# A change to a kernel

A Trainium2 kernel in Tile for eight cores. Each change is traced through the code before it is run; then its result is given, and at the end why.

## The inputs

From the reference program:

~~~python
kernel_name = 'mk_macaron_d1_jaxref_r4_05bff1'
~~~

The reference program's inputs, by name, type and shape, before any split over the cores:

~~~text
L0_attn_x: bfloat16 [2, 2048, 256]
L0_attn_Wp: bfloat16 [256, 40]
L0_attn_bp: bfloat16 [40]
L0_attn_Wv: bfloat16 [256, 256]
L0_attn_Wo: bfloat16 [256, 256]
L0_ffn_attn_nw: bfloat16 [256]
L0_ffn_attn_nb: bfloat16 [256]
L0_ffn_wg: bfloat16 [256, 8]
L0_ffn_inter_w: bfloat16 [8, 256, 1024]
L0_ffn_inter_b: bfloat16 [8, 1024]
L0_ffn_output_w: bfloat16 [8, 1024, 256]
L0_ffn_output_b: bfloat16 [8, 256]
L0_ffn_res_inter_w: bfloat16 [256, 1024]
L0_ffn_res_inter_b: bfloat16 [1024]
L0_ffn_res_output_w: bfloat16 [1024, 256]
L0_ffn_res_output_b: bfloat16 [256]
L0_ffn_res_coef: bfloat16 [256, 2]
~~~

## The kernel

This version passes the check below. Parts that the changes do not touch are left out, as marked.

~~~python
import concourse.bass as bass
import concourse.tile as tile
from concourse import mybir
from concourse.replica_groups import get_cc_xor_peer_info
F32 = mybir.dt.float32
F16 = mybir.dt.float16
BF16 = mybir.dt.bfloat16
I32 = mybir.dt.int32
U32 = mybir.dt.uint32
ALU = mybir.AluOpType
ACT = mybir.ActivationFunctionType
AX = mybir.AxisListType
# ... lines 13 to 22 left out
class Kernel:
    def __init__(self, tc, ins, outs):
        self.tc, self.nc, self.ins, self.out = tc, tc.nc, ins, outs[0]
    def constants(self, cp):
# ... lines 27 to 31 left out
        self.wgc = cp.tile([128, 2, 10], BF16, name="wgc_bf")
        self.colb = cp.tile([128, 20], BF16, name="colb")
        def column(lo, n, name, eng):
            src = ins[name][:] if len(ins[name].shape) == 1 else ins[name][0, :]
            eng.dma_start(out=self.colb[:, lo:lo + n], in_=src.rearrange("(k p) -> p k", p=128))
# ... lines 37 to 39 left out
        nc.scalar.dma_start(out=self.wgc[:, :, 0:8], in_=ins["L0_ffn_wg"].rearrange("(k p) e -> p k e", p=128))
        column(2, 2, "L0_ffn_attn_nb", nc.sync)
        nc.scalar.dma_start(out=self.wgc[:, :, 8:10], in_=ins["L0_ffn_res_coef"].rearrange("(k p) e -> p k e", p=128))
# ... lines 43 to 50 left out
        def load_late(lo, hi):
            for t, src in late_loads[lo:hi]:
# ... lines 53 to 70 left out
        def tile(name, shape, dt=F32, fill=None):
            t = cp.tile(shape, dt, name=name)
            if fill is not None:
                nc.gpsimd.memset(t[:], fill)
            return t
        def select(name, dt, op):
            t = tile(name, [128, 128], dt)
            nc.gpsimd.affine_select(out=t[:], in_=ones[:], compare_op=op, fill=0.0, base=0, pattern=[[1, 128]], channel_multiplier=-1)
            return t
        def ramp(ap, step, n, base=0, mult=0):
            nc.gpsimd.iota(ap, pattern=[[step, n]], base=base, channel_multiplier=mult, allow_small_or_imprecise_dtypes=True)
        self.fill = cp.tile([128, 512], BF16, name="fill")
        nc.vector.memset(self.fill[:], 0.5)
        self.idb = select("idb", BF16, ALU.is_equal)
        self.half = tile("half", [128, 4], fill=-0.5)
        self.epsr = tile("epsr", [128, 2], fill=1e-5)
# ... lines 87 to 100 stand in the diff
        self.nrow = tile("nrow", [32, 130], F16)
# ... lines 102 to 145 stand in the diff
            nc.gpsimd.memset(self.row[32:33, :], 0.0)
# ... lines 147 to 153 stand in the diff
            self.upper16 = select("upper16", F16, ALU.is_gt)
        self.constants_late = constants_late
        def constants_attention():
            self.causal = select("causal", F16, ALU.is_ge)
            for d in range(5):
                nc.gpsimd.memset(wf[:, :, (1 << d):(2 << d)], sum(2.0 ** -k for k in range(d + 1, 6)) / 5.0)
            nc.gpsimd.memset(wf[:, :, 0:1], 0.0)
            for b in range(2):
                nc.gpsimd.memset(self.snd[b][:, :, :, 32:33], 1.0)
            nc.gpsimd.memset(self.kf[:, :, 0:1], 1.0)
            nc.gpsimd.memset(self.kt[:], 0.0)
            nc.gpsimd.memset(self.qt[:], 0.0)
        self.constants_attention = constants_attention
        def setup_routing():
            nc.vector.tensor_copy(self.cols[:, 4:20], self.colb[:, 4:20])
            nc.vector.tensor_copy(self.myrev[:], self.rev8[:, bass.ds(pid, 1)])
        self.setup_routing = setup_routing
        def setup_blocks():
            mp4 = tile("mp4", [32, 4])
            for b in range(2):
                nc.vector.tensor_scalar(out=mp4[:, 2 * b:2 * b + 2], in0=io32[:, bass.ds(pid * 2 + 16 * b, 2)], scalar1=jcol[:], scalar2=None, op0=ALU.is_gt)
            nc.vector.tensor_copy(self.mpre[:], mp4[:].unsqueeze(2).to_broadcast([32, 4, 128]))
        self.setup_blocks = setup_blocks
        def setup_wcol(ps):
            pw = ps.tile([128, 128], F16, name="pw", tag="sm")
            nc.tensor.transpose(pw[:], wf[:].rearrange("p a f -> p (a f)"), self.id16[:])
            nc.vector.tensor_copy(self.wcol[:], pw[:, 0:1])
        self.setup_wcol = setup_wcol
    def stat_tiles(self, sp):
        self.st = sp.tile([128, 4, 6], F32, name="st")
        self.mv = sp.tile([128, 4, 2], F32, name="mv")
        self.sq = sp.tile([128, 2, 4], F32, name="sq")
        self.rs = sp.tile([128, 2, 4], F32, name="rs")
        self.nms = sp.tile([128, 4], F32, name="nms")
        self.dum = sp.tile([128, 2], F32, name="dum")
    def bn(self, xt, i):
        self.nc.vector.bn_stats(out=self.st[:, i, :], in_=xt[:, i, :])
    def ag(self, i):
        self.nc.vector.bn_aggr(out=self.mv[:, i, :], in_=self.st[:, i, :])
    def eps(self, lo, hi, e):
        nc = self.nc
        nc.vector.tensor_scalar(out=self.sq[:, e, lo:hi], in0=self.mv[:, lo:hi, 1], scalar1=self.epsr[:, e:e + 1], scalar2=None, op0=ALU.add)
    def pow(self, lo, hi, e):
        self.nc.gpsimd.tensor_tensor(out=self.rs[:, e, lo:hi], in0=self.sq[:, e, lo:hi], in1=self.half[:, lo:hi], op=ALU.pow)
    def neg_mean(self, lo, hi, e):
        self.nc.vector.scalar_tensor_tensor(out=self.nms[:, lo:hi], in0=self.mv[:, lo:hi, 0], scalar=-1.0, in1=self.rs[:, e, lo:hi],
                                            op0=ALU.mult, op1=ALU.mult)
    def spin(self, n, cols=512):
        spun = self.pool.tile([128, 512], F32, name="spun", tag="ph", bufs=3)
        for _ in range(n):
            self.nc.tensor.matmul(spun[:, 0:cols], lhsT=self.fill[:, 0:128], rhs=self.fill[:, 0:cols], start=True, stop=True)
    def load_table(self, func):
        self.nc.scalar.activation(out=self.dum[:, 1:2], in_=self.dum[:, 0:1], func=func)
    def normed(self, z16, xt, i, e):
        self.nc.scalar.activation(out=z16[:, i, :], in_=xt[:, i, :], func=ACT.Identity, scale=self.rs[:, e, i:i + 1], bias=self.nms[:, i:i + 1])
    def send_z(self, cc, n, z16, i):
        zv = self.zall[n][:, :].rearrange("(b r i p) c -> b i p r c", b=2, r=8, p=128)
        return cc.remote_dma_broadcast_einops(zv[i // 2, i % 2], z16[:, i, :], remote_sem=self.sems[3 * n], repeat="R p c -> S p R c", exact_deps=True)
    def route(self, sp, cc, n, lg, lo, hi):
        nc = self.nc
        if lo == 0:
            self.lgs = sp.tile([128, 4, 10], F32, name="lgs")
            self.mx = sp.tile([128, 4, 2], F32, name="mx")
            self.oh = sp.tile([128, 4, 8], F32, name="oh")
            self.vme = sp.tile([128, 4], F32, name="vme")
            self.inc_v = 0
        t, T = slice(lo, hi), hi - lo
        lgs, oh = self.lgs[:, t, :], self.oh[:, t, :]
        rs_all = self.rs[:, 1, t].unsqueeze(2).to_broadcast([128, T, 10])
        if n == 0:
            nc.vector.tensor_tensor(out=lgs, in0=lg[:], in1=rs_all, op=ALU.mult)
# ... lines 225 to 231 stand in the diff
        nc.vector.tensor_reduce(out=self.vme[:, t], in_=oh, axis=AX.X, op=ALU.max)
        for b in range(lo // 2, hi // 2):
            self.inc_v += cc.remote_dma_broadcast_einops(self.vall[n][:, b, :, :], self.vme[:, 2 * b:2 * b + 2], remote_sem=self.sems[3 * n + 1],
                                                         repeat="R p f -> S p R f")
    def front(self, sp, pp, cc, xt):
# ... lines 237 to 289 stand in the diff
        s_z, s_v, s_y = self.sems[3 * n:3 * n + 3]
        zall, yall, vall = self.zall[n], self.yall[n], self.vall[n]
        mv, rs, nms, cols = self.mv, self.rs, self.nms, self.cols
        self.route(sp, cc, n, lg, 0 if n == 0 else 2, 4)
# ... lines 294 to 302 stand in the diff
        for i in range(4):
            for k in range(2):
                nc.tensor.transpose(zt[k][:, i * 128:(i + 1) * 128], z16[:, i, k * 128:(k + 1) * 128], self.id16[:])
            if n == 1 and i < 3:
                self.spin(1)
        at16 = sp.tile([128, 2, 512], F16, name="at16")
        def affine(dst, src, k, eng):
            if eng is nc.scalar:
                nc.scalar.activation(out=dst, in_=src, func=ACT.Identity, scale=cols[:, k:k + 1], bias=cols[:, 2 + k:3 + k])
            else:
                nc.vector.tensor_scalar(out=dst, in0=src, scalar1=cols[:, k:k + 1], scalar2=cols[:, 2 + k:3 + k], op0=ALU.mult, op1=ALU.add)
        self.spin(3)
        affine(at16[:, 0, :], zt[0][:], 0, nc.scalar)
# ... lines 316 to 320 left out
        hr = sp.tile([128, 8, 512], F16, name="hid")
        def res1(m):
            ph = pp.tile([128, 512], F32, name="ph", bufs=3)
            for k in range(2):
                nc.tensor.matmul(ph[:], lhsT=self.rw1[:, k, m * 128:(m + 1) * 128], rhs=at16[:, k, :], start=k == 0, stop=k == 1)
            nc.scalar.activation(out=hr[:, m, :], in_=ph[:], func=ACT.Gelu_apprx_tanh, bias=cols[:, 12 + m:13 + m])
        pos = []
        def res2(h):
            pos.append(pp.tile([128, 2, 256], F32, name="pr", tag="tr", bufs=2))
            for u in range(2):
                for k in range(8):
                    i = 2 * h + u
                    nc.tensor.matmul(pos[h][:, u, :], lhsT=hr[:, k, i * 128:(i + 1) * 128], rhs=self.rw2[:, k, :], start=k == 0, stop=k == 7)
# ... lines 334 to 350 stand in the diff
        nc.vector.tensor_scalar(out=g1[0:32, :], in0=self.io16[:], scalar1=pb[:, 0:1], scalar2=None, op0=ALU.is_ge)
        nc.vector.tensor_scalar(out=row[0:32, 128:129], in0=pb[:, 0:1], scalar1=-1.0, scalar2=None, op0=ALU.mult)
        nc.vector.tensor_copy(nrow[:, 128:129], pb[:, 0:1])
        nc.vector.tensor_scalar(out=g3[:], in0=self.io16[:], scalar1=pb[:, 1:2], scalar2=None, op0=ALU.is_ge)
        ct = sp.tile([128, 4], F32, name="ct")
        tok = sp.tile([128, 4], U32, name="tok")
        junk = sp.tile([128, 128], F16, name="junk")
        xe = sp.tile([128, 4, 256], F16, name="xe")
        sels = []
        for c in range(4):
            sel = pp.tile([128, 130], F32, name="sel", tag="tr" if c < 2 else "po", bufs=2)
            nc.tensor.matmul(sel[:], lhsT=g1[0:33, c * 128:(c + 1) * 128], rhs=row[0:33, :], start=True, stop=False)
            nc.tensor.matmul(sel[:], lhsT=g3[:, c * 128:(c + 1) * 128], rhs=nrow[:], start=False, stop=True)
            sels.append(sel)
        for c, sel in enumerate(sels):
            nc.vector.tensor_scalar(out=junk[:], in0=sel[:, 0:128], scalar1=sel[:, 128:129], scalar2=None,
                                    op0=ALU.is_le, op1=ALU.add, accum_out=ct[:, c:c + 1])
            nc.vector.tensor_tensor(out=tok[:, c:c + 1], in0=sel[:, 129:130], in1=ct[:, c:c + 1], op=ALU.add)
        cc.wait_inc(s_z, self.inc_z, acquire=[zall[:, :]])
        for c in range(4):
            nc.gpsimd.indirect_dma_start(out=xe[:, c, :], out_offset=None, in_=zall[:, :],
                                         in_offset=bass.IndirectOffsetOnAxis(ap=tok[:, c:c + 1], axis=0))
        if n == 0:
            self.load_late(3, 99)
        oha = sp.tile([128, 8, 32], F16, name="oha")
        nc.vector.tensor_tensor(out=oha[:], in0=vflat.unsqueeze(1).to_broadcast([128, 8, 32]),
                                in1=self.rev8[:].unsqueeze(2).to_broadcast([128, 8, 32]), op=ALU.is_equal)
        oho = sp.tile([128, 4, 8], F16, name="oho")
# ... lines 379 to 389 stand in the diff
            nc.tensor.matmul(pc[:, e:e + 1], lhsT=oha[:, e, :], rhs=self.ones16[:], start=True, stop=True)
        cnt = sp.tile([32, 8], F16, name="cnt")
        nc.vector.tensor_copy(cnt[:], pc[:])
        ae = sp.tile([128, 2, 512], F16, name="ae")
        he = sp.tile([128, 8, 512], F16, name="hide")
        ye = sp.tile([128, 4, 256], F16, name="ye")
        def load_half(h):
            for k in range(2):
                xt_ = pp.tile([128, 256], F16, name="xet", tag="tr", bufs=2)
                for u in range(2):
                    nc.tensor.transpose(xt_[:, u * 128:(u + 1) * 128], xe[:, 2 * h + u, k * 128:(k + 1) * 128], self.id16[:])
                affine(ae[:, k, h * 256:(h + 1) * 256], xt_[:], k, nc.scalar if k == 0 and h == 0 else nc.vector)
        def first(h, m):
            ph = pp.tile([128, 256], F32, name="pf", tag="ph", bufs=3)
            for k in range(2):
                nc.tensor.matmul(ph[:], lhsT=self.ew1[:, k, m * 128:(m + 1) * 128], rhs=ae[:, k, h * 256:(h + 1) * 256],
                                 start=k == 0, stop=k == 1)
            nc.scalar.activation(out=he[:, m, h * 256:(h + 1) * 256], in_=ph[:], func=ACT.Gelu_apprx_tanh, bias=cols[:, 4 + m:5 + m])
        yv = yall[:, :].rearrange("(r i p) c -> i p r c", i=4, p=128)
        inc_y = 0
        def send_y(po, c):
            nc.vector.tensor_tensor(out=ye[:, c, :], in0=po[:, c % 2, :], in1=self.eb2[:], op=ALU.add)
            return cc.remote_dma_broadcast_einops(yv[c], ye[:, c, :], remote_sem=s_y, repeat="R p c -> S p R c", exact_deps=True)
        pse = {}
        def seconds(h, k):
            if k == 0:
                pse[h] = pp.tile([128, 2, 256], F32, name="po", bufs=2)
            for u in range(2):
# ... lines 418 to 428 stand in the diff
        nc.vector.tensor_tensor(out=lsel[:], in0=pl[:], in1=oho[:], op=ALU.mult)
        loc = sp.tile([128, 4], F32, name="loc")
        nc.vector.tensor_reduce(out=loc[:], in_=lsel[:], axis=AX.X, op=ALU.add)
        sl = sp.tile([128, 4], F32, name="sl")
        nc.vector.tensor_scalar(out=sl[:], in0=vme[:], scalar1=-512.0, scalar2=4096.0, op0=ALU.mult, op1=ALU.add)
        slot = sp.tile([128, 4], U32, name="slot")
        nc.vector.scalar_tensor_tensor(out=slot[:], in0=loc[:], scalar=511.0, in1=sl[:], op0=ALU.min, op1=ALU.add)
        nc.vector.tensor_reduce(out=mx[:, :, 1], in_=lgs[:, :, 8:10], axis=AX.X, op=ALU.max)
        es = sp.tile([128, 4, 10], F32, name="es")
        nc.vector.tensor_tensor(out=es[:, :, 0:8], in0=lgs[:, :, 0:8], in1=mx8, op=ALU.subtract)
        nc.vector.tensor_tensor(out=es[:, :, 8:10], in0=lgs[:, :, 8:10], in1=mx[:, :, 1:2].to_broadcast([128, 4, 2]), op=ALU.subtract)
        bsc = sp.tile([128, 4, 2], F32, name="bsc")
        nc.vector.tensor_scalar(out=bsc[:, :, 0], in0=rs[:, 0, :], scalar1=0.5, scalar2=1.0, op0=ALU.mult, op1=ALU.add)
        nc.vector.scalar_tensor_tensor(out=bsc[:, :, 1], in0=mv[:, :, 0], scalar=-0.5, in1=rs[:, 0, :], op0=ALU.mult, op1=ALU.mult)
        base = sp.tile([128, 4, 256], F32, name="base")
        for i in range(4):
            nc.gpsimd.tensor_scalar(out=base[:, i, :], in0=xt[:, i, :], scalar1=bsc[:, i, 0:1], scalar2=bsc[:, i, 1:2], op0=ALU.mult, op1=ALU.add)
        for m in range(2, 18):
            if m == 5:
                load_half(1)
# ... lines 449 to 457 left out
        sm = sp.tile([128, 4, 2], F32, name="sms")
        nc.vector.tensor_reduce(out=sm[:, :, 0], in_=es[:, :, 0:8], axis=AX.X, op=ALU.add)
        nc.vector.tensor_reduce(out=sm[:, :, 1], in_=es[:, :, 8:10], axis=AX.X, op=ALU.add)
        nc.vector.reciprocal(sm[:], sm[:])
        hc0 = sp.tile([128, 4], F32, name="hc0")
        wm = sp.tile([128, 4], F32, name="wm")
        nc.vector.scalar_tensor_tensor(out=hc0[:], in0=es[:, :, 8], scalar=0.5, in1=sm[:, :, 1], op0=ALU.mult, op1=ALU.mult)
        nc.vector.scalar_tensor_tensor(out=wm[:], in0=es[:, :, 9], scalar=0.5, in1=sm[:, :, 1], op0=ALU.mult, op1=ALU.mult)
        nc.vector.tensor_tensor(out=wm[:], in0=wm[:], in1=sm[:, :, 0], op=ALU.mult)
        nc.vector.scalar_tensor_tensor(out=wm[:], in0=loc[:], scalar=512.0, in1=wm[:], op0=ALU.is_lt, op1=ALU.mult)
        for i in range(4):
            nc.vector.scalar_tensor_tensor(out=base[:, i, :], in0=self.rb2[:], scalar=hc0[:, i:i + 1], in1=base[:, i, :],
                                           op0=ALU.mult, op1=ALU.add)
        res2(0)
        if n == 0:
            self.setup_wcol(pp)
            self.setup_lead(sp, pp)
        res2(1)
        if n == 0:
# ... lines 477 to 489 stand in the diff
        self.wvc = sp.tile([128, 2, 256], F16, name="wvc")
        self.wpc = sp.tile([128, 2, 40], F16, name="wpc")
        for w, o, wc, n in ((self.wp, 256, self.wpc, 40), (self.wv, 0, self.wvc, 256)):
            for k in range(2):
                nc.tensor.matmul(pm[:, o:o + n], lhsT=self.ones256b[:], rhs=w[:, k, :], start=k == 0, stop=k == 1)
        pms = sp.tile([128, 296], F32, name="pms")
        nc.scalar.activation(out=pms[:], in_=pm[:, 0:296], func=ACT.Copy)
        for w, o, wc, n in ((self.wp, 256, self.wpc, 40), (self.wv, 0, self.wvc, 256)):
            nc.gpsimd.tensor_tensor(out=wc[:], in0=w[:], in1=pms[:, o:o + n].unsqueeze(1).to_broadcast([128, 2, n]), op=ALU.subtract)
    def lead_turn(self, sp, pp, i):
        nc = self.nc
        ht = pp.tile([128, 2, 128], F16, name="ht", tag="tr", bufs=2)
        for k in range(2):
            nc.tensor.transpose(ht[:, k, :], self.h16[:, i, k * 128:(k + 1) * 128], self.id16[:])
        hts = sp.tile([128, 2, 128], F16, name="hts", bufs=4)
        nc.scalar.activation(out=hts[:], in_=ht[:], func=ACT.Copy)
        return hts
    def lead_product(self, pp, hts, apart=False):
        nc = self.nc
        pv = pp.tile([128, 512], F32, name="pv", tag="ph", bufs=3)
        pa = pp.tile([128, 40], F32, name="pa", tag="sm")[:] if apart else pv[:, 256:296]
# ... lines 511 to 515 left out
    def lead_values(self, pv, i, eng):
# ... lines 517 to 520 left out
        else:
            nc.vector.tensor_scalar(out=out, in0=src, scalar1=rs, scalar2=None, op0=ALU.mult)
    def lead_paths(self, sp, pv, i):
        nc = self.nc
        lin = sp.tile([128, 40], F32, name="lin", bufs=2)
        nc.vector.scalar_tensor_tensor(out=lin[:], in0=pv[1], scalar=self.rs[:, 0, i:i + 1], in1=self.bp[:], op0=ALU.mult, op1=ALU.add)
        nc.scalar.activation(out=self.snd[i // 2][:, :, i % 2, 33:38], in_=lin[:].rearrange("p (h d) -> p h d", h=8), func=ACT.Tanh, scale=0.5)
    def exchange_heads(self, cc, b):
        part = self.rcv[:, 16 * b:16 * b + 16, :]
        s = self.sems[(6, 12)[b]]
        inc = cc.remote_dma_broadcast_einops(part.rearrange("p (r i) f -> p r (i f)", r=8), self.snd[b][:].rearrange("p s i f -> p s (i f)"),
                                             remote_sem=s, rearrange="R P S F -> S P R F")
        cc.wait_inc(s, inc, acquire=[part])
    def exchange_back(self, cc, b):
        s = self.sems[(7, 13)[b]]
        inc = cc.remote_dma_broadcast_einops(self.cr[b][:].rearrange("p r i d -> p r (i d)"),
                                             self.cs[:, 16 * b:16 * b + 16, :].rearrange("p (s i) d -> p s (i d)", s=8),
                                             remote_sem=s, rearrange="R P S F -> S P R F")
        cc.wait_inc(s, inc, acquire=[self.cr[b][:]])
    def turned_heads(self, sp, i, name):
        cta = sp.tile([128, 2, 4, 32], F16, name=name, bufs=2)
        self.nc.vector.tensor_copy(cta[:], self.cr[i // 2][:, :, i % 2, :].rearrange("p (k r) d -> p k r d", k=2))
        return cta
    def attend(self, sp, pp, ppool, cc):
        nc, kf, kt, qt, rcv, cs = self.nc, self.kf, self.kt, self.qt, self.rcv, self.cs
        offs = [0, 512, 1024, 896]
        def features(eng, lo, n):
            t = slice(lo, lo + n)
            for d in range(5):
                w = 1 << d
                eng.tensor_tensor(out=kf[:, t, w:2 * w], in0=kf[:, t, 0:w],
                                  in1=rcv[:, t, 33 + d:34 + d].to_broadcast([128, n, w]), op=ALU.mult)
# ... lines 553 to 557 left out
        def keys(t0, n, eng):
            eng.tensor_scalar(out=kt[0:32, t0:t0 + n, :], in0=qt[0:32, t0:t0 + n, :], scalar1=self.wcol[0:32, :], scalar2=0.0, op0=ALU.mult, op1=ALU.add)
# ... lines 560 to 573 left out
        for nb, (b, Q) in enumerate(self.order):
            chunks += [(nb, "a"), (nb, "b")] + [(nb, c) for c in range(0, 4 * Q, 2)]
        state, psum = {}, {}
        avs = pp.tile([128, 2, 4, 64], F32, name="av", bufs=1)
        def score(n):
# ... lines 579 to 582 left out
            def mm(dst, j, lo):
                nc.tensor.matmul(dst, lhsT=kt[:, j, :], rhs=qall[:, lo:512], start=True, stop=True)
            s = psum[n] = pp.tile([128, 2, 512], F32, name="s", bufs=3)
# ... lines 586 to 594 left out
        def exponent(n):
# ... lines 596 to 600 left out
            if c == "a":
                nc.scalar.activation(out=diag[:, 0:1024], in_=s[:].rearrange("p a q -> p (a q)"), func=ACT.Exp)
                for t in (0, 1, 3):
                    nc.vector.tensor_tensor(out=diag[:, offs[t]:offs[t] + 128], in0=diag[:, offs[t]:offs[t] + 128], in1=self.causal[:], op=ALU.mult)
            elif c == "b":
                nc.scalar.activation(out=diag[:, 1024:1280], in_=s[:, 0, 0:256], func=ACT.Exp)
                nc.vector.tensor_tensor(out=diag[:, 1024:1152], in0=diag[:, 1024:1152], in1=self.causal[:], op=ALU.mult)
            else:
                nc.scalar.activation(out=full[:, c:c + 2, :], in_=s[:], func=ACT.Exp)
        def values(n):
# ... lines 611 to 624 left out
            for x, (i, lhs, jj) in enumerate(todo):
                nc.tensor.matmul(av[:, i, 0:33], lhsT=lhs, rhs=rcv[:, 16 * b + jj, 0:33], start=first and x == 0,
                                 stop=final and x == len(todo) - 1, skip_group_check=True)
            if final:
# ... lines 629 to 631 left out
                nc.vector.tensor_tensor(out=cs[:, q0:q0 + 4, :], in0=av[:, :, 0:32], in1=rc[:].to_broadcast([128, 4, 32]), op=ALU.mult)
        def x_logits(step):
            if step < 4:
                part = (self.h16, self.l16)[step // 2]
                t = pp.tile([128, 2, 256], F16, name="tp")
                for u in range(2):
                    i = 2 * (step % 2) + u
                    for k in range(2):
                        nc.tensor.transpose(t[:, k, u * 128:(u + 1) * 128], part[:, i, k * 128:(k + 1) * 128], self.id16[:])
                if step % 2 == 0:
                    self.xs2[step // 2] = sp.tile([128, 2, 512], F16, name="xs2%d" % (step // 2))
                lo = 256 * (step % 2)
                nc.vector.tensor_copy(self.xs2[step // 2][:, :, lo:lo + 256], t[:])
            elif step == 4:
                t = pp.tile([128, 4, 10], F32, name="tp")
                terms = [(self.xs2[0], self.gh), (self.xs2[0], self.gl), (self.xs2[1], self.gh)]
                for i in range(4):
                    for m, (x, g) in enumerate(terms):
# ... lines 650 to 660 left out
            else:
                t = pp.tile([128, 2, 10], F32, name="tp")
                for j in range(2):
                    for m, g in enumerate((self.gh, self.gl)):
# ... lines 665 to 668 left out
                nc.vector.tensor_tensor(out=self.wgl[:], in0=t[:], in1=self.wgh[:], op=ALU.subtract)
        own = {}
        def merge_0(step):
            i = step % 2
            if step < 2:
                if step == 0:
                    self.z16 = sp.tile([128, 4, 256], F16, name="z16")
# ... lines 676 to 679 left out
                own[i] = sp.tile([128, 2, 128], F16, name="cts", bufs=4)
                nc.vector.tensor_copy(own[i][:], t[:])
            elif step < 4:
                t = pp.tile([128, 256], F32, name="tp")
                for k, part in enumerate((self.h16, self.l16)):
                    nc.tensor.matmul(t[:], lhsT=self.id16[:], rhs=part[:, i, :], start=k == 0, stop=False)
# ... lines 686 to 688 left out
                self.bn(self.x2, i)
                self.ag(i)
                self.eps(i, i + 1, 1)
                self.pow(i, i + 1, 1)
            elif step < 6:
                self.neg_mean(i, i + 1, 1)
                nc.vector.tensor_scalar(out=self.z16[:, i, :], in0=self.x2[:, i, :], scalar1=self.rs[:, 1, i:i + 1], scalar2=self.nms[:, i:i + 1],
                                        op0=ALU.mult, op1=ALU.add)
                inc = self.send_z(cc, 1, self.z16, i)
                self.inc_z = inc if i == 0 else self.inc_z + inc
# ... lines 699 to 702 left out
            else:
                self.route(sp, cc, 1, own["lg"], 0, 2)
        features(nc.vector, 12, 4)
        features(nc.gpsimd, 0, 12)
        pka = pp.tile([128, 4, 512], F16, name="pka", tag="s", bufs=3)
        pkb = pp.tile([128, 16, 128], F16, name="pkb", tag="s", bufs=3)
# ... lines 709 to 721 left out
        nc.gpsimd.tensor_tensor(out=self.l16[:], in0=self.x1[:], in1=self.h16[:], op=ALU.subtract)
# ... lines 723 to 738 left out
        for n in range(N):
# ... lines 740 to 748 left out
            if n > 1 and chunks[n - 2][0] == 3 and chunks[n - 1][0] == 4:
                with self.tc.If(self.bounded < 128):
                    self.attend_shifted(sp, pp, 0)
                self.exchange_back(cc, 0)
        values(N - 2)
        values(N - 1)
    def attend_shifted(self, sp, pp, b):
        nc, tc, kt, qt, rcv, cs = self.nc, self.tc, self.kt, self.qt, self.rcv, self.cs
        at = sp.tile([128, 2048], F32, name="at")
        nc.gpsimd.iota(at[:], pattern=[[1, 2048]], base=0, channel_multiplier=0, allow_small_or_imprecise_dtypes=True)
        last = sp.tile([128, 16], F32, name="last")
        nc.gpsimd.iota(last[:], pattern=[[128, 16]], base=0, channel_multiplier=1, allow_small_or_imprecise_dtypes=True)
# ... lines 761 to 764 left out
        with tc.For_i(0, 16) as j:
            nc.vector.tensor_scalar(out=low[:], in0=at[:], scalar1=last[:, bass.ds(j, 1)], scalar2=-3e38, op0=ALU.is_gt, op1=ALU.mult)
            for x in range(4):
# ... lines 768 to 770 left out
                part = low[:, x * 512:(x + 1) * 512]
                nc.vector.tensor_tensor(out=part, in0=t[:], in1=part, op=ALU.add)
            nc.vector.tensor_reduce(out=top[:, 0:1], in_=low[:], axis=AX.X, op=ALU.max)
            nc.vector.tensor_scalar(out=top[:, 1:2], in0=top[:, 0:1], scalar1=-1.0, scalar2=None, op0=ALU.mult)
# ... lines 775 to 784 left out
            nc.vector.tensor_scalar(out=cs[:, bass.ds(j + 16 * b, 1), :].rearrange("p o f -> p (o f)"), in0=av[:, 0:32], scalar1=top[:, 1:2],
                                    scalar2=None, op0=ALU.mult)
    def gate_products(self, out, cts):
        for t, g in enumerate((self.wgh, self.wgl)):
            for k in range(2):
                self.nc.tensor.matmul(out, lhsT=cts[:, k, :], rhs=g[:, k, :], start=t == 0 and k == 0, stop=t == 1 and k == 1)
    def merge(self, sp, pp, cc, xo):
        nc, z16 = self.nc, self.z16
        self.exchange_back(cc, 1)
        lg = pp.tile([128, 2, 10], F32, name="lg", tag="sm")
        ctss, sums = {}, {}
        for i in (2, 3):
            sums[i] = pp.tile([128, 256], F32, name="pq", tag="po", bufs=2)
            for k, part in enumerate((self.h16, self.l16)):
                nc.tensor.matmul(sums[i][:], lhsT=self.id16[:], rhs=part[:, i, :], start=k == 0, stop=False)
        self.spin(4)
        ctas = {i: self.turned_heads(sp, i, "cta") for i in (2, 3)}
        for i in (2, 3):
            pt = pp.tile([128, 2, 128], F16, name="pt", tag="tr", bufs=2)
            for k in range(2):
                nc.tensor.transpose(pt[:, k, :], ctas[i][:, k, :, :].rearrange("p r d -> p (r d)"), self.id16[:])
            ctss[i] = sp.tile([128, 2, 128], F16, name="cts", bufs=4)
            nc.scalar.activation(out=ctss[i][:], in_=pt[:], func=ACT.Copy)
        for i in (2, 3):
# ... lines 809 to 811 left out
            self.ag(i)
            self.eps(i, i + 1, 1)
            self.pow(i, i + 1, 1)
            self.gate_products(lg[:, i - 2, :], ctss[i])
        for i in (2, 3):
            self.neg_mean(i, i + 1, 1)
            nc.scalar.activation(out=z16[:, i, :], in_=sums[i][:], func=ACT.Identity, scale=self.rs[:, 1, i:i + 1], bias=self.nms[:, i:i + 1])
# ... lines 819 to 821 left out
        self.spin(4)
        return z16, lg, keep
    def to_rank_0(self, cc, every, part):
        for arm in self.tc.SwitchCoreId([mybir.EngineType.Pool], n=128):
            r = arm.logical % 8
            for i in part:
                s = self.sems[8 + i]
                if r:
                    to = get_cc_xor_peer_info(arm.logical, r)
                    cc.remote_dma(every[:, r, i, :], every[:, 0, i, :], remote_sem=s, pid=to.peer_pid, routing_id=to.peer_routing_id,
                                  dma_engine_mask=to.peer_dma_mask)
                else:
                    inc = sum(get_cc_xor_peer_info(arm.logical ^ x, x).peer_dma_mask.bit_count() for x in range(1, 8))
                    cc.wait_inc(s, inc, acquire=[every[:, 1:8, i, :]])
    def run(self):
# ... lines 837 to 840 left out
        with tc.sbuf_pool(name="cp", bufs=1) as cp, tc.sbuf_pool(name="sp", bufs=1) as sp:
# ... lines 842 to 855 left out
            every = cp.tile([128, 8, 4, 256], BF16, name="every")
            x1 = self.x1 = cp.tile([128, 4, 256], F32, name="x1")
            x2 = self.x2 = cp.tile([128, 4, 256], F32, name="x2")
            self.h16 = cp.tile([128, 4, 256], F16, name="h16")
            self.l16 = cp.tile([128, 4, 256], F16, name="l16")
            shared = [a[:, :] for a in self.zall + self.yall] + [v[:] for v in self.vall]
            shared += [self.rcv[:], every[:]] + [c[:] for c in self.cr]
            with tc.collective(replica_groups=GROUPS, shared_outs=shared, sems=14) as cc:
                self.sems = cc.sems
                with tc.psum_pool(name="psf0", bufs=1, reuse_waits="tile") as pp, tc.manual_schedule(**order):
                    self.stat_tiles(sp)
                    self.pool = pp
                    self.constants(cp)
# ... lines 869 to 875 stand in the diff
                        bn, ag = lambda i: self.bn(x1, i), self.ag
                        def root(lo, hi):
                            self.eps(lo, hi, 0)
                            self.pow(lo, hi, 0)
                        def half(i):
                            nc.scalar.activation(out=self.h16[:, i, :], in_=x1[:, i, :], func=ACT.Copy)
                        turn = lambda i: self.lead_turn(sp, pp, i)
                        product = lambda t: self.lead_product(pp, t)
                        values = lambda pv, i: self.lead_values(pv, i, nc.scalar)
                        paths = lambda pv, i: self.lead_paths(sp, pv, i)
                        total(0)
                        half(0)
                        bn(0)
# ... lines 889 to 891 left out
                        half(1)
                        ag(0)
                        bn(1)
                        t1 = turn(1)
                        p1 = product(t1)
                        ag(1)
                        root(0, 2)
                        total(2)
                        half(2)
                        bn(2)
# ... lines 902 to 907 left out
                        ag(2)
# ... lines 909 to 911 left out
                        self.exchange_heads(cc, 0)
                        bn(3)
                        t3 = turn(3)
                        ag(3)
# ... lines 916 to 919 left out
                        values(p3, 3)
                        paths(p3, 3)
                    self.ffn(sp, pp, cc, 0, self.xbf, z16, lg, finish0)
                    self.exchange_heads(cc, 1)
                    self.spin(4)
                with tc.psum_pool(name="psa", bufs=1, reuse_waits="tile") as pp, tc.sbuf_pool(name="pp", bufs=2) as ppool, tc.manual_schedule(**order):
                    self.branching = mybir.ALL_ENGINES
                    self.attend(sp, pp, ppool, cc)
                    with tc.If(self.bounded < 128):
                        self.attend_shifted(sp, pp, 1)
                    self.load_table(ACT.Gelu_apprx_tanh)
                with tc.psum_pool(name="psf1", bufs=1, reuse_waits="tile") as pp, tc.manual_schedule(**order):
# ... lines 932 to 943 stand in the diff
                    self.ffn(sp, pp, cc, 1, x2, z16, lg, finish1)
def kernel(tc, ins, outs):
    Kernel(tc, ins, outs).run()
~~~

## The check

Each version is built for the chip and then run in the instruction-level simulator with its race detector on. The run must end, and the outputs must be finite and agree with the reference within bounds. A version can fail by a data race, a semaphore race, a deadlock, NaN or inf, wrong values, a read of memory that it has not written, or a refusal by the build. The simulator fills memory that was never written with NaN and refuses most reads of bytes that still belong to an earlier tile. Tile gives a tile its slot at its first write; tiles of one tag take their slots in the order in which the code first writes them, while other ready work may be reordered; a deadlock over slots is found when the kernel is built.

## Change 1, to the kernel above

~~~diff
--- before.py
+++ after.py
@@ -87,14 +87,12 @@
         nc.gpsimd.memset(self.epsr[:, 1:2], 1e-17)
         self.onesb = tile("onesb", [1, 128], BF16, fill=1.0)
         self.ones256b = tile("ones256b", [128, 128], BF16, fill=1.0 / 256.0)
-        ones256 = tile("ones256", [128, 128], fill=1.0 / 256.0)
+        onesh = tile("onesh", [128, 128], F16, fill=1.0)
         self.rev8 = tile("rev8", [128, 8])
         ramp(self.rev8[:], -1, 8, base=8)
         self.id16 = select("id16", F16, ALU.is_equal)
-        self.id32 = select("id32", F32, ALU.is_equal)
         self.zero = tile("zero", [32, 128], fill=0.0)
         self.io16 = tile("io16", [32, 512], F16)
-        ramp(self.io16[:], 1, 512)
         self.g1 = tile("g1", [64, 512], F16)
         self.g3 = tile("g3", [32, 512], F16)
         self.row = tile("row", [64, 130], F16)
@@ -102,44 +100,52 @@
         self.cols = tile("cols", [128, 20])
         self.myrev = tile("myrev", [128, 1])
         self.bw = tile("bw", [128, 10])
+        self.csum = tile("csum", [128, 10])
+        self.g0h = tile("g0h", [128, 2, 10], F16)
+        self.g0l = tile("g0l", [128, 2, 10], F16)
         self.gh = tile("gh", [128, 2, 10], F16)
         self.gl = tile("gl", [128, 2, 10], F16)
         gw = tile("gw", [128, 2, 10])
-        w32 = tile("w32", [128, 2, 10])
-        bcol = tile("bcol", [128, 2, 128])
+        gc = tile("gc", [128, 2, 10])
+        bcol = tile("bcol", [128, 2, 128], BF16)
         self.mpre = tile("mpre", [32, 4, 128], F16)
         self.wcol = tile("wcol", [128, 1])
         io32 = tile("io32", [32, 32])
         jcol = tile("jcol", [32, 1])
         wf = tile("wf", [128, 4, 32], F16)
         def setup_gate(ps):
-            def scaled(k):
-                nc.vector.tensor_scalar(out=gw[:, k, :], in0=w32[:, k, :], scalar1=self.cols[:, k:k + 1], scalar2=None, op0=ALU.mult)
-            def shifts(k):
-                nc.gpsimd.tensor_copy(bcol[:, k, :], self.cols[:, 2 + k:3 + k].to_broadcast([128, 128]))
             def step0():
+                nc.gpsimd.tensor_copy(bcol[:], self.colb[:, 2:4].unsqueeze(2).to_broadcast([128, 2, 128]))
+            def step1():
+                nc.vector.tensor_tensor(out=gw[:], in0=self.wgc[:], in1=self.colb[:, 0:2].unsqueeze(2).to_broadcast([128, 2, 10]), op=ALU.mult)
+            def step2():
+                nc.vector.tensor_copy(self.g0h[:], gw[:])
+            def step3():
+                nc.vector.tensor_tensor(out=self.g0l[:], in0=gw[:], in1=self.g0h[:], op=ALU.subtract)
+            def step4():
+                self.pm = ps.tile([128, 2, 10], F32, name="pm", tag="po", bufs=2)
+                for t, g in enumerate((self.g0h, self.g0l)):
+                    for k in range(2):
+                        nc.tensor.matmul(self.pm[:, 0, :], lhsT=onesh[:], rhs=g[:, k, :], start=t == 0 and k == 0, stop=t == 1 and k == 1)
+                for k in range(2):
+                    nc.tensor.matmul(self.pm[:, 1, :], lhsT=bcol[:, k, :], rhs=self.wgc[:, k, :], start=k == 0, stop=k == 1)
+            def step5():
                 nc.vector.tensor_copy(self.cols[:, 0:4], self.colb[:, 0:4])
-                nc.vector.tensor_copy(w32[:], self.wgc[:])
-            def step1():
-                scaled(0)
-                scaled(1)
-                self.pm = ps.tile([128, 10], F32, name="pm", tag="sm")
-                for k in range(2):
-                    nc.tensor.matmul(self.pm[:], lhsT=ones256[:], rhs=gw[:, k, :], start=k == 0, stop=k == 1)
-            def step2():
-                shifts(0)
-                shifts(1)
-                self.pmb = ps.tile([128, 10], F32, name="pmb", tag="po", bufs=2)
-                for k in range(2):
-                    nc.tensor.matmul(self.pmb[:], lhsT=bcol[:, k, :], rhs=w32[:, k, :], start=k == 0, stop=k == 1)
-            def step3():
-                nc.vector.tensor_tensor(out=gw[:], in0=gw[:], in1=self.pm[:].unsqueeze(1).to_broadcast([128, 2, 10]), op=ALU.subtract)
-                nc.vector.tensor_copy(self.gh[:], gw[:])
-                nc.vector.tensor_tensor(out=self.gl[:], in0=gw[:], in1=self.gh[:], op=ALU.subtract)
-            def step4():
-                nc.vector.tensor_copy(self.bw[:], self.pmb[:])
-            return step0, step1, step2, step3, step4
+                nc.vector.tensor_copy(self.csum[:], self.pm[:, 0, :])
+                nc.vector.tensor_copy(self.bw[:], self.pm[:, 1, :])
+            return step0, step1, step2, step3, step4, step5
+        def centre_gate():
+            nc.vector.scalar_tensor_tensor(out=gc[:], in0=self.csum[:].unsqueeze(1).to_broadcast([128, 2, 10]), scalar=-1.0 / 256.0, in1=gw[:],
+                                           op0=ALU.mult, op1=ALU.add)
+            nc.vector.tensor_copy(self.gh[:], gc[:])
+            nc.vector.tensor_tensor(out=self.gl[:], in0=gc[:], in1=self.gh[:], op=ALU.subtract)
+        self.centre_gate = centre_gate
         self.setup_gate = setup_gate
+        def constants_route():
+            self.id32 = select("id32", F32, ALU.is_equal)
+            ramp(self.io16[:], 1, 512)
+            ramp(self.g1[32:33, :], 1, 512)
+        self.constants_route = constants_route
         def constants_late():
             self.upper = select("upper", F32, ALU.is_gt)
             self.upperi = select("upperi", F32, ALU.is_ge)
@@ -147,7 +153,6 @@
             nc.gpsimd.memset(self.row[32:33, 128:129], 1.0)
             ramp(self.row[0:32, 129:130], 0, 1, mult=128)
             ramp(self.nrow[:, 129:130], 0, 1, mult=-128)
-            ramp(self.g1[32:33, :], 1, 512)
             ramp(io32[:], 1, 32)
             ramp(jcol[:], 0, 1, mult=1)
             self.ones16 = tile("ones16", [128, 1], F16, fill=1.0)
@@ -225,7 +230,8 @@
         else:
             nc.vector.tensor_tensor(out=lgs, in0=lg[:], in1=self.lx[:, t, :], op=ALU.add)
             nc.vector.tensor_tensor(out=lgs, in0=lgs, in1=rs_all, op=ALU.mult)
-        nc.vector.tensor_tensor(out=lgs, in0=lgs, in1=self.bw[:].unsqueeze(1).to_broadcast([128, T, 10]), op=ALU.add)
+        shift = self.gt[:] if n == 0 else self.bw[:].unsqueeze(1).to_broadcast([128, T, 10])
+        nc.vector.tensor_tensor(out=lgs, in0=lgs, in1=shift, op=ALU.add)
         nc.vector.tensor_reduce(out=self.mx[:, t, 0], in_=lgs[:, :, 0:8], axis=AX.X, op=ALU.max)
         nc.vector.tensor_tensor(out=oh, in0=lgs[:, :, 0:8], in1=self.mx[:, t, 0:1].to_broadcast([128, T, 8]), op=ALU.is_equal)
         nc.vector.tensor_tensor(out=oh, in0=oh, in1=self.rev8[:].unsqueeze(1).to_broadcast([128, T, 8]), op=ALU.mult)
@@ -237,53 +243,56 @@
         nc = self.nc
         z16 = sp.tile([128, 4, 256], F16, name="z16")
         xp = pp.tile([128, 2, 512], BF16, name="xp", tag="tr", bufs=2)
-        self.spin(3)
         for i in range(4):
             for k in range(2):
                 nc.tensor.transpose(xp[:, k, i * 128:(i + 1) * 128], xt[:, i, k * 128:(k + 1) * 128], self.idb[:])
         xs = sp.tile([128, 2, 512], BF16, name="xs")
-        for h in range(2):
+        def half(h):
             nc.scalar.activation(out=xs[:, :, h * 256:(h + 1) * 256], in_=xp[:, :, h * 256:(h + 1) * 256], func=ACT.Copy)
         gate = self.setup_gate(pp)
-        bn, ag, eps, nm = self.bn, self.ag, lambda i: self.eps(i, i + 1, 1), lambda i: self.neg_mean(i, i + 1, 1)
-        pw = lambda i: self.pow(i, i + 1, 1)
+        bn, ag = self.bn, self.ag
+        eps, nm, pw = lambda lo, hi: self.eps(lo, hi, 1), lambda lo, hi: self.neg_mean(lo, hi, 1), lambda lo, hi: self.pow(lo, hi, 1)
         bn(xt, 0)
         ag(0)
+        eps(0, 1)
+        pw(0, 1)
+        gate[0]()
         bn(xt, 1)
-        eps(0)
-        pw(0)
+        bn(xt, 2)
         ag(1)
-        bn(xt, 2)
-        eps(1)
-        pw(1)
-        gate[0]()
-        ag(2)
-        gate[1]()
-        gate[2]()
-        eps(2)
-        pw(2)
-        nm(0)
+        nm(0, 1)
+        eps(1, 2)
+        pw(1, 2)
+        half(0)
         self.normed(z16, xt, 0, 1)
         self.inc_z = self.send_z(cc, 0, z16, 0)
+        half(1)
         bn(xt, 3)
+        gate[1]()
+        ag(2)
+        gate[2]()
+        ag(3)
         gate[3]()
-        ag(3)
-        nm(1)
+        eps(2, 4)
+        pw(2, 4)
+        nm(1, 2)
         self.normed(z16, xt, 1, 1)
-        eps(3)
-        pw(3)
-        self.inc_z += self.send_z(cc, 0, z16, 1)
-        nm(2)
-        self.normed(z16, xt, 2, 1)
-        gate[4]()
-        nm(3)
-        self.normed(z16, xt, 3, 1)
-        self.constants_late()
         lg = pp.tile([128, 4, 10], F32, name="lg", tag="sm")
         for i in range(4):
-            for t, g in enumerate((self.gh, self.gl)):
+            for t, g in enumerate((self.g0h, self.g0l)):
                 for k in range(2):
                     nc.tensor.matmul(lg[:, i, :], lhsT=xs[:, k, i * 128:(i + 1) * 128], rhs=g[:, k, :], start=t == 0 and k == 0, stop=t == 1 and k == 1)
+            if i == 1:
+                gate[4]()
+        gate[5]()
+        nm(2, 4)
+        for i in (2, 3):
+            self.normed(z16, xt, i, 1)
+        self.gt = sp.tile([128, 4, 10], F32, name="gt")
+        nc.vector.tensor_tensor(out=self.gt[:], in0=self.csum[:].unsqueeze(1).to_broadcast([128, 4, 10]),
+                                in1=self.nms[:].unsqueeze(2).to_broadcast([128, 4, 10]), op=ALU.mult)
+        nc.vector.tensor_tensor(out=self.gt[:], in0=self.gt[:], in1=self.bw[:].unsqueeze(1).to_broadcast([128, 4, 10]), op=ALU.add)
+        self.constants_route()
         return z16, lg
     def ffn(self, sp, pp, cc, n, xt, z16, lg, finish):
         nc, tc = self.nc, self.tc
@@ -294,9 +303,10 @@
         lgs, mx, vme = self.lgs, self.mx, self.vme
         rev = self.rev8[:].unsqueeze(1).to_broadcast([128, 4, 8])
         mx8 = mx[:, :, 0:1].to_broadcast([128, 4, 8])
-        for i in (2, 3):
+        for i in ((1, 2, 3) if n == 0 else (2, 3)):
             self.inc_z += self.send_z(cc, n, z16, i)
         if n == 0:
+            self.constants_late()
             self.load_late(0, 3)
         cc.wait_inc(s_v, self.inc_v, acquire=[vall[:]])
         zt = [pp.tile([128, 512], F16, name="zt", tag="tr", bufs=2) for _ in range(2)]
@@ -334,17 +344,15 @@
         vflat = vall[:].rearrange("p b r i -> p (b r i)")
         vt = pp.tile([32, 128], F32, name="vt", tag="sm")
         nc.tensor.transpose(vt[:], vflat, self.id32[:])
-        res1(0)
         mt = sp.tile([32, 128], F32, name="mt")
         nc.vector.tensor_scalar(out=mt[:], in0=vt[:], scalar1=self.myrev[0:32, :], scalar2=None, op0=ALU.is_equal)
         cum = sp.tile([32, 128], F32, name="cum")
         nc.vector.tensor_tensor_scan(out=cum[:], data0=mt[:], data1=self.zero[:], initial=0.0, op0=ALU.add, op1=ALU.add)
-        res1(1)
+        res1(0)
         pb = pp.tile([32, 2], F32, name="pb", tag="sm")
         nc.tensor.matmul(pb[:, 0:1], lhsT=self.upper[0:32, 0:32], rhs=cum[:, 127:128], start=True, stop=True)
         nc.tensor.matmul(pb[:, 1:2], lhsT=self.upperi[0:32, 0:32], rhs=cum[:, 127:128], start=True, stop=True)
-        res1(2)
-        res1(3)
+        res1(1)
         row, nrow, g1, g3 = self.row, self.nrow, self.g1, self.g3
         nc.gpsimd.tensor_scalar(out=nrow[:, 0:128], in0=cum[:], scalar1=-1.0, scalar2=0.0, op0=ALU.mult, op1=ALU.add)
         nc.vector.tensor_copy(row[0:32, 0:128], cum[:])
@@ -379,11 +387,12 @@
         nc.vector.tensor_tensor(out=oho[:], in0=vme[:].unsqueeze(2).to_broadcast([128, 4, 8]), in1=rev, op=ALU.is_equal)
         if n == 0:
             self.setup_blocks()
+            self.centre_gate()
         self.eps(0, 4, 0)
         self.pow(0, 4, 0)
         if n == 0:
             self.constants_attention()
-        for m in range(4, 8):
+        for m in range(2, 8):
             res1(m)
         pc = pp.tile([32, 8], F32, name="pc", tag="sm")
         for e in range(8):
@@ -418,11 +427,11 @@
                 c = 2 * h + u
                 nc.tensor.matmul(pse[h][:, u, :], lhsT=he[:, k, c * 128:(c + 1) * 128], rhs=self.ew2[:, k, :],
                                  start=k == 0 and u == 0, stop=k == 7, skip_group_check=True)
-        load_half(0)
         pl = pp.tile([128, 4, 8], F32, name="pl", tag="sm")
         for i in range(4):
             nc.tensor.matmul(pl[:, i, :], lhsT=self.upper16[:], rhs=oho[:, i, :], start=True, stop=False)
             nc.tensor.matmul(pl[:, i, :], lhsT=self.mpre[:, i, :], rhs=cnt[:], start=False, stop=True)
+        load_half(0)
         first(0, 0)
         first(0, 1)
         lsel = sp.tile([128, 4, 8], F32, name="lsel")
@@ -477,13 +486,15 @@
             self.spin(10)
         cc.wait_inc(s_y, inc_y, acquire=[yall[:, :]])
         me = sp.tile([128, 4, 256], F16, name="me")
-        for i in range(4):
+        def mine(i):
             nc.gpsimd.indirect_dma_start(out=me[:, i, :], out_offset=None, in_=yall[:, :],
                                          in_offset=bass.IndirectOffsetOnAxis(ap=slot[:, i:i + 1], axis=0))
+        for i in range(4 if n == 0 else 3):
+            mine(i)
         for i in range(4):
             nc.vector.scalar_tensor_tensor(out=base[:, i, :], in0=pos[i // 2][:, i % 2, :], scalar=hc0[:, i:i + 1], in1=base[:, i, :],
                                            op0=ALU.mult, op1=ALU.add)
-        finish(me, wm, base)
+        finish(me, wm, base, mine)
     def setup_lead(self, sp, pp):
         nc = self.nc
         pm = pp.tile([128, 512], F32, name="pm2", tag="ph", bufs=3)
@@ -869,7 +880,7 @@
                     nc.vector.memset(self.dum[:], 0.0)
                     self.load_table(ACT.Gelu_apprx_tanh)
                     z16, lg = self.front(sp, pp, cc, self.xbf)
-                    def finish0(me, wm, base):
+                    def finish0(me, wm, base, mine):
                         def total(i):
                             nc.vector.scalar_tensor_tensor(out=x1[:, i, :], in0=me[:, i, :], scalar=wm[:, i:i + 1], in1=base[:, i, :],
                                                            op0=ALU.mult, op1=ALU.add)
@@ -932,12 +943,14 @@
                     self.pool = pp
                     z16, lg, self.keep = self.merge(sp, pp, cc, x2)
                     o = self.out.rearrange("b (r i p) d -> b i p r d", r=8, p=128)
-                    def finish1(me, wm, base):
-                        for part in ((0, 1), (2,), (3,)):
+                    def finish1(me, wm, base, mine):
+                        for part in ((0,), (1,), (2,), (3,)):
                             for i in part:
                                 nc.vector.scalar_tensor_tensor(out=every[:, 0, i, :], in0=me[:, i, :], scalar=wm[:, i:i + 1], in1=base[:, i, :],
                                                                op0=ALU.mult, op1=ALU.add)
                             self.to_rank_0(cc, every, part)
+                            if part == (0,):
+                                mine(3)
                         with tc.If(self.rank < 1):
                             for i in range(4):
                                 nc.sync.dma_start(out=o[i // 2, i % 2], in_=every[:, :, i, :])
~~~

### Trace

1. The diff, in order.
 - Constants: `ones256` becomes `onesh` (F16, 1.0). `id32` and the `io16` ramp leave the early part.
 - Gate tiles: `csum`, `g0h`, `g0l` and `gc` are new, `w32` goes, and `bcol` turns BF16.
 - `setup_gate`: six steps; one PSUM tile `pm` [128,2,10] in tag "po" replaces two tiles in "sm" and "po". `centre_gate` is split off.
 - `constants_route`: takes `id32`, `io16` and the `g1[32:33]` ramp, the last out of `constants_late`.
 - `route`: for n==0 the shift is `self.gt`.
 - `front`: a spin is dropped, statistics are regrouped, logits use `g0h`/`g0l`, `gt` is built, and only z block 0 is sent.
 - `ffn`: sends blocks 1 to 3 for n==0, calls `constants_late` there, moves `res1` calls, calls `centre_gate`, and puts `pl` before `load_half(0)`.
 - End of `ffn`: the `mine` helper. In the second ffn gather 3 is deferred into `finish1`, whose parts become four.

2. Is a removed name still read? `ones256` and `w32` were locals read only in the replaced `setup_gate`; `setup_lead` reads `ones256b`, which stays. `pmb` was read only by the old step4. In `front`, the local `half(h)` does not touch `self.half`, which `pow` reads through the object. SBUF falls: 256 bytes saved on `onesh`, 512 on `bcol`, against roughly 360 added.

3. Is the new algebra the old one? Old: logits from centred weights, `lg*rs + bw`. New: with z = x*rs + nms, the sum of g*z is `lg*rs + nms*sum(g)`. `pm[:,0,:]` is a ones product over both k and over hi and lo, so all 128 partitions hold sum(g). `gt = csum*nms + bw`, and `route` adds it after the `rs` product. `neg_mean` gives `-mean*rs`, the right sign. `centre_gate` computes `-csum/256 + gw`, the old mean subtraction. The BF16 product carries about 16 significant bits, and the F16 hi and lo parts cover it as before. Accumulation is fp32. Values agree to rounding.

4. Do the groups in `pm` disturb each other? Group 0 issues four matmuls, start on t=0,k=0 and stop on t=1,k=1; then group 1 issues two with start at k=0. Both share a bank. The Trainium skill's PSUM page states that `first_mm` clears the bank's bits but not its data, and group 0 has ended by then. `gate[4]` sits between `lg` blocks 1 and 2, but `lg` is in "sm" and `pm` in "po", so the banks differ. Within `lg` the four groups run one after another. Step5 reads `pm` on VectorE, one PSUM input per instruction.

5. Are the gate inputs written before use? `gate[0]` fills `bcol` on GpSimd from `colb[:,2:4]`, loaded by `column(2, 2, ...)`. `gate[1]` reads `wgc`, loaded by the two scalar-queue DMAs, and `colb[:,0:2]`; the load of those columns lies in left-out lines, and the old kernel read them through `cols[:, 0:4]`. `gate[2]` and `gate[3]` write `g0h` and `g0l` ahead of the `lg` matmuls. F16 by F16 and BF16 by BF16 operands are used, and BF16 `xs` with an F16 `g` keeps the pairing of dtypes. GpSimd touches only SBUF.

6. Statistics by hand. `eps(0,1)` and `pow(0,1)`, then `eps(1,2)` and `pow(1,2)`, then `eps(2,4)` and `pow(2,4)` cover columns 0 to 3; `ag(2)` and `ag(3)` precede the last pair. `nm(0,1)`, `nm(1,2)` and `nm(2,4)` write all of `nms` before `gt` reads four columns. Each `normed` follows its `nm`. `epsr` and `half` have enough columns.

7. Do z sends still total? Front sets `inc_z` from block 0; `ffn` adds blocks 1, 2 and 3 for n==0, and 2 and 3 for n==1, where `merge_0` sent 0 and 1. Four sends each, and every wait on `s_z` comes afterwards. All four z rows are normed before their sends.

8. Moved constants. `id32` is first read by the `vt` transpose in `ffn`, after `front` ran `constants_route`. `io16` and `g1[32:33]` are first read by the `is_ge` operations and the `sel` matmul. `constants_late` now runs after `route` but ahead of `upper` in `pb`, `row`, `upper16`, `ones16`, and `setup_blocks`. `route` itself reads only `rev8`, still built early. `gh` and `gl` come from `centre_gate` in the first ffn, and their printed readers are in `x_logits`, inside `attend`. `gw` is no longer changed in place, so `centre_gate` finds the raw product.

9. Could the slots lock up? "sm" has one slot: `lg`, `vt`, `pb`, `pc`, `pl`. `lg` frees after `route`; `pc` frees when `cnt` is copied, and `cnt` precedes `pl` in code. `pl` before `load_half(0)` makes PE wait on VectorE for `cnt`, `oho` and, for n==0, `mpre`; those are issued before the VectorE affine of `load_half`, so no cycle forms. `lsel` later frees `pl`. "po" holds `pm` first, freed by step5, then `sel` 2 and 3. `res1` runs 0, 1, then 2 to 7, each m once; "ph" rotates three slots, each freed by its Gelu. `res2` still comes after all eight.

10. Is the deferred gather ordered? For n==1, `mine(0..2)` are issued, then `finish1` does part 0, the Pool switch, then `mine(3)`. `me[:,3,:]` is first read at part (3,), two parts later. `slot` was computed long before, and `yall` was acquired by the `s_y` wait before any gather.

11. Could the wait of rank 0 in part 0 stall everything? Rank 0 waits on `sems[8]` before its own `mine(3)`. Peers raise it after their part 0, which needs only gathers already issued and y data that rank 0 has already sent. No peer waits on rank 0 past that. Each i keeps its own semaphore, 8 to 11, so splitting (0,1) mixes no counts. `every[:,1:8,i,:]` remains acquired per i before the output DMA. Only Pool enters the switch; VectorE's wait for `me[:,3]` is a DMA completion that Tile tracks. In n==0, `finish0` takes the `mine` argument unused, after `mine(0..3)`.

12. Weighing. The riskiest new access is the gather into `me[:,3,:]` after the Pool switch; `cc.wait_inc(s_y, inc_y, acquire=[yall[:, :]])` ahead of it and the read only in part (3,) close it. Next is the shared `pm` bank, closed by the finished first group. No printed line leads to a failure; the schedule settings and some loads are left out. The forecast is a pass.

Verdict before the run: it passes the check (chance of passing: 87 in 100).

### Result

The version passed the check.

## Why change 1 passed

A near version read memory that it had not written, or went out of bounds:

~~~text
concourse.bass_interp.WorkerFailure: Worker process crashed during simulation: 1 (exit code 1), 2 (exit code 1), 3 (exit code 1), 4 (exit code 1), 8 (exit code 1)
Worker 1 raised RuntimeError: Attempt to read data for sbuf tensor cols_192 (id: 60) accessed memory that's uninitialized
(The other workers' errors are in this exception's `raised`, and on stderr.)
~~~

From that version to this one:

~~~diff
--- before.py
+++ after.py
@@ -131,4 +131,5 @@
                     nc.tensor.matmul(self.pm[:, 1, :], lhsT=bcol[:, k, :], rhs=self.wgc[:, k, :], start=k == 0, stop=k == 1)
             def step5():
+                nc.vector.tensor_copy(self.cols[:, 0:4], self.colb[:, 0:4])
                 nc.vector.tensor_copy(self.csum[:], self.pm[:, 0, :])
                 nc.vector.tensor_copy(self.bw[:], self.pm[:, 1, :])
@@ -170,5 +171,5 @@
         self.constants_attention = constants_attention
         def setup_routing():
-            nc.vector.tensor_copy(self.cols[:], self.colb[:])
+            nc.vector.tensor_copy(self.cols[:, 4:20], self.colb[:, 4:20])
             nc.vector.tensor_copy(self.myrev[:], self.rev8[:, bass.ds(pid, 1)])
         self.setup_routing = setup_routing
~~~

The easiest place to break was the first four columns of `cols`. `affine` reads `cols[:, k:k + 1]` and `cols[:, 2 + k:3 + k]` for `at16`, while `setup_routing` fills only `self.cols[:, 4:20]`. The old gate wrote columns 0 to 3 in `step0`. The change rebuilds the gate to read `colb` directly, so the gate itself no longer needs that copy. It is kept in the new `step5`: `nc.vector.tensor_copy(self.cols[:, 0:4], self.colb[:, 0:4])`, and `gate[5]()` runs in `front`, ahead of `ffn`.

The near version drops the `step5` line and lets `setup_routing` copy all of `cols`. Its run stopped on a read of `cols_192` as "memory that's uninitialized". Both versions copy columns 4 to 19 in `setup_routing`, so only columns 0 to 3 lost an earlier writer. The reader is likely `affine`, reached before the `setup_routing` call; that call is not printed, and the message does not name the instruction. The rule, from the check and the message, is that bytes must be written before they are read.

The new sums hold too: `gt` is `csum*nms + bw`, and `centre_gate` works from `gw`, which no longer changes in place. The deferred `mine(3)` follows the `acquire=[yall[:, :]]` declaration and precedes the read of `me[:, 3, :]`.

The trace in hindsight. The forecast was right, but no step asked who writes `cols[:, 0:4]` before `affine`; those are the columns over which the near version failed. Steps 3, 8 and 10 close the other main risks.

Step 9, "`lg`, `vt`, `pb`, `pc`, `pl`": for n==0 tag "sm" also takes `pw` and `pa`, after `pl`.

Step 10, "two parts later": the read is in the third part after `mine(3)`; two parts stand between.

Step 11, "Rank 0 waits on `sems[8]` before its own `mine(3)`": `wait_inc` only declares the count and holds no engine; later accesses of `every[:, 1:8, 0, :]` wait.

Step 5 rested on a left-out line for `colb[:, 0:2]`. The pass settles that load for the simulator, not for a chip; a deadlock over slots would have been found when the kernel was built.

To carry over. When a setup step is rewritten to read its source directly, look for later readers of the copy it used to make, and check that each column range is still written before its first read.
